# Low half of the first-layer expert weights built by an accumulating DMA instead of a Pool subtraction

A Trainium2 kernel in raw Bass, reviewed for correctness before it was run.

## The reference

~~~python
import numpy as np
import jax
import jax.numpy as jnp
def _softmax(x, axis=-1):
    return jax.nn.softmax(x, axis=axis)
def _gelu(x):
    return jax.nn.gelu(x, approximate=True)
def _silu(x):
    return jax.nn.silu(x)
def _sigmoid(x):
    return jax.nn.sigmoid(x)
def _layernorm(x, axis=-1, eps=1e-05):
    m = jnp.mean(x, axis=axis, keepdims=True)
    v = jnp.var(x, axis=axis, keepdims=True)
    return (x - m) / jnp.sqrt(v + eps)
def _scatter_add(tgt, idx, src, axis=0):
    return tgt.at[idx].add(src)
def _segment_sum(src, seg, n):
    return jax.ops.segment_sum(src, seg, n)
kernel_name = 'mk_macaron_d1_jaxref_r8_f65872'
def setup_inputs(seed: int=0):
    np.random.seed(seed)
    _w = jnp.asarray
    def _L0_attn_setup():
        import jax, jax.numpy as jnp
        import numpy as np
        HEADS = 8
        DIM_HEAD = 128
        ATTN_MATRIX_SCALE = 1.5
        SCALE = DIM_HEAD ** (-0.5)
        def _split_heads(t):
            b, n, _ = t.shape
            t = t.reshape(b, n, HEADS, DIM_HEAD)
            return t.transpose(2, 0, 1, 3).reshape(HEADS, b * n, DIM_HEAD)
        key = jax.random.key(seed)
        ks = jax.random.split(key, 7)
        b, n, m = (2, 256, 256)
        qd, cd, inner = (128, 96, HEADS * DIM_HEAD)
        x = jax.random.normal(ks[0], (b, n, qd), dtype=jnp.float32)
        context = jax.random.normal(ks[1], (b, m, cd), dtype=jnp.float32)
        Wq = jax.random.normal(ks[2], (qd, inner), dtype=jnp.float32) * qd ** (-0.5)
        Wk = jax.random.normal(ks[3], (cd, inner), dtype=jnp.float32) * cd ** (-0.5)
        Wv = jax.random.normal(ks[4], (cd, inner), dtype=jnp.float32) * cd ** (-0.5)
        Wout = jax.random.normal(ks[5], (inner, qd), dtype=jnp.float32) * inner ** (-0.5)
        bout = jnp.zeros((qd,), dtype=jnp.float32)
        return {'x': x, 'context': context, 'Wq': Wq, 'Wk': Wk, 'Wv': Wv, 'Wout': Wout, 'bout': bout}
    _L0_attn_in = _L0_attn_setup()
    def _L0_ffn_setup():
        import jax, jax.numpy as jnp
        import numpy as np
        D_MODEL = 128
        D_FF = 512
        NUM_EXPERTS = 8
        key = jax.random.key(seed)
        ks = jax.random.split(key, 8)
        scale_in = 1.0 / np.sqrt(D_MODEL)
        scale_ff = 1.0 / np.sqrt(D_FF)
        x = jax.random.normal(ks[0], (4, 256, D_MODEL), dtype=jnp.float32)
        gate_w = jax.random.uniform(ks[1], (NUM_EXPERTS, D_MODEL), jnp.float32, -scale_in, scale_in)
        gate_b = jax.random.uniform(ks[2], (NUM_EXPERTS,), jnp.float32, -scale_in, scale_in)
        expert_bias = jnp.zeros((NUM_EXPERTS,), dtype=jnp.float32)
        w1 = jax.random.uniform(ks[3], (NUM_EXPERTS, D_MODEL, D_FF), jnp.float32, -scale_in, scale_in)
        b1 = jax.random.uniform(ks[4], (NUM_EXPERTS, D_FF), jnp.float32, -scale_in, scale_in)
        w2 = jax.random.uniform(ks[5], (NUM_EXPERTS, D_FF, D_MODEL), jnp.float32, -scale_ff, scale_ff)
        b2 = jax.random.uniform(ks[6], (NUM_EXPERTS, D_MODEL), jnp.float32, -scale_ff, scale_ff)
        return {'x': x, 'gate_w': gate_w, 'gate_b': gate_b, 'expert_bias': expert_bias, 'w1': w1, 'b1': b1, 'w2': w2, 'b2': b2}
    _L0_ffn_in = _L0_ffn_setup()
    _d = {'L0_attn_x': _L0_attn_in['x'], 'L0_attn_context': _L0_attn_in['context'], 'L0_attn_Wq': _L0_attn_in['Wq'], 'L0_attn_Wk': _L0_attn_in['Wk'], 'L0_attn_Wv': _L0_attn_in['Wv'], 'L0_attn_Wout': _L0_attn_in['Wout'], 'L0_attn_bout': _L0_attn_in['bout'], 'L0_ffn_gate_w': _L0_ffn_in['gate_w'], 'L0_ffn_gate_b': _L0_ffn_in['gate_b'], 'L0_ffn_expert_bias': _L0_ffn_in['expert_bias'], 'L0_ffn_w1': _L0_ffn_in['w1'], 'L0_ffn_b1': _L0_ffn_in['b1'], 'L0_ffn_w2': _L0_ffn_in['w2'], 'L0_ffn_b2': _L0_ffn_in['b2']}
    _x0 = _d['L0_attn_x']
    _d['L0_attn_x'] = jax.random.normal(jax.random.fold_in(jax.random.key(seed), 1), (16, 256, 128), dtype=_x0.dtype)
    del _x0
    return _d
def reference(L0_attn_x, L0_attn_context, L0_attn_Wq, L0_attn_Wk, L0_attn_Wv, L0_attn_Wout, L0_attn_bout, L0_ffn_gate_w, L0_ffn_gate_b, L0_ffn_expert_bias, L0_ffn_w1, L0_ffn_b1, L0_ffn_w2, L0_ffn_b2):
    def _L0_attn_ref(x, context, Wq, Wk, Wv, Wout, bout):
        import jax, jax.numpy as jnp
        import numpy as np
        HEADS = 8
        DIM_HEAD = 128
        ATTN_MATRIX_SCALE = 1.5
        SCALE = DIM_HEAD ** (-0.5)
        def _split_heads(t):
            b, n, _ = t.shape
            t = t.reshape(b, n, HEADS, DIM_HEAD)
            return t.transpose(2, 0, 1, 3).reshape(HEADS, b * n, DIM_HEAD)
        b, n, _ = x.shape
        qh = _split_heads(jnp.einsum('bnq,qi->bni', x, Wq))
        kh = _split_heads(jnp.einsum('bmc,ci->bmi', context, Wk))
        vh = _split_heads(jnp.einsum('bmc,ci->bmi', context, Wv))
        sim = jnp.einsum('hid,hjd->hij', qh, kh) * SCALE
        mean = jnp.mean(sim, axis=-1, keepdims=True)
        sim = (sim - mean) * ATTN_MATRIX_SCALE + mean
        attn = jax.nn.softmax(sim, axis=-1)
        out = jnp.einsum('hij,hjd->hid', attn, vh)
        out = out.reshape(HEADS, b, n, DIM_HEAD).transpose(1, 2, 0, 3)
        out = out.reshape(b, n, HEADS * DIM_HEAD)
        return jnp.einsum('bni,iq->bnq', out, Wout) + bout
    def _L0_ffn_ref(x, gate_w, gate_b, expert_bias, w1, b1, w2, b2):
        import jax, jax.numpy as jnp
        import numpy as np
        D_MODEL = 128
        D_FF = 512
        NUM_EXPERTS = 8
        gate_logits = jnp.einsum('bsd,ed->bse', x, gate_w) + gate_b + expert_bias
        top_idx = jnp.argmax(gate_logits, axis=-1)
        out = jnp.zeros_like(x)
        for e in range(NUM_EXPERTS):
            mask = (top_idx == e)[..., None].astype(x.dtype)
            h = jax.nn.relu(jnp.einsum('bsd,df->bsf', x, w1[e]) + b1[e])
            y = jnp.einsum('bsf,fd->bsd', h, w2[e]) + b2[e]
            out = out + mask * y
        return out
    x = L0_attn_x
    x = x + 0.5 * _L0_ffn_ref(_layernorm(x, axis=-1), L0_ffn_gate_w, L0_ffn_gate_b, L0_ffn_expert_bias, L0_ffn_w1, L0_ffn_b1, L0_ffn_w2, L0_ffn_b2)
    x = x + _L0_attn_ref(_layernorm(x, axis=-1), L0_attn_context, L0_attn_Wq, L0_attn_Wk, L0_attn_Wv, L0_attn_Wout, L0_attn_bout)
    x = x + 0.5 * _L0_ffn_ref(_layernorm(x, axis=-1), L0_ffn_gate_w, L0_ffn_gate_b, L0_ffn_expert_bias, L0_ffn_w1, L0_ffn_b1, L0_ffn_w2, L0_ffn_b2)
    return x
_drawn_inputs = setup_inputs
def setup_inputs(seed=0):
    import zlib
    import numpy as np
    out = dict(_drawn_inputs(seed))
    spreads = {'L0_attn_bout': (0.0, 0.1), 'L0_ffn_expert_bias': (0.0, 0.1)}
    factors = {}
    for name, (base, spread) in spreads.items():
        noise = np.random.default_rng([zlib.crc32(name.encode()), seed]).standard_normal(out[name].shape)
        drawn = base * np.exp(spread * noise) if base else spread * noise
        out[name] = jnp.asarray(drawn.astype(out[name].dtype))
    for name, factor in factors.items():
        out[name] = (out[name] * factor).astype(out[name].dtype)
    return out
~~~

## The kernel before

This version passed the check below.

Parts that the change does not touch are left out, as marked.

~~~python
import concourse.bass as bass
from concourse import mybir
from contextlib import ExitStack
P = 128
EPS = 1e-05
def macaron_kernel(nc, x, context, Wq, Wk, Wv, Wout, bout, gate_w, gate_b, expert_bias, w1, b1, w2, b2, out):
    fp32, f32r, i32, bf16, fp16 = (mybir.dt.float32, mybir.dt.float32r, mybir.dt.int32, mybir.dt.bfloat16,
                                   mybir.dt.float16)
    ALU = mybir.AluOpType
    ACT = mybir.ActivationFunctionType
    AX = mybir.AxisListType
    ds = bass.ds
    N = x.shape[0] * x.shape[1]
    D = x.shape[2]
    T = N // P
    KEYS = context.shape[0] * context.shape[1]
    KC = KEYS // P
    C = context.shape[2]
    H = Wq.shape[1] // D
    SCALE = float(D) ** -0.5
    SHARPEN = 1.5
    E, F = w1.shape[0], w1.shape[2]
    FC = F // P
    SLOTS = T + E - 1
    G = 4
    NG = T // G
    CH = 8
    NCH = T // CH
    HALF = T // 2
    ROW = D + 3
    SHIFT, RSTD, ID = D, D + 1, D + 2
    R = 12
    x_rows = x.rearrange("b n d -> (b n) d").rearrange("(p t) d -> p t d", t=T)
    out_rows = out.rearrange("b n d -> (b n) d")
    xs = nc.dram_tensor("x_stats", [N, ROW], fp32, kind="Internal").ap()
    xs_rows = xs.rearrange("(p t) w -> p t w", t=T)
    x1 = nc.dram_tensor("x1_packed", [N + P, ROW], fp32, kind="Internal").ap()
    REGION = T + 1
    EMPTY = SLOTS - T
    slots = nc.dram_tensor("slots", [(E * REGION + EMPTY) * P, ROW], fp32, kind="Internal").ap()
    slot_tiles = slots.rearrange("(j p) w -> p j w", p=P)
    ctx = ExitStack()
    with ctx:
        def sb(name, shape, dt, where=ctx):
            return where.enter_context(nc.sbuf_tensor(name, shape, dt))
        def sem(name):
            return ctx.enter_context(nc.semaphore(name))
        ROWS = sb("rows", [P, T, ROW], fp32)
        W1H = sb("w1_hi", [P, E, F], f32r)
        W1L = sb("w1_lo", [P, E, F], f32r)
        W2HL = sb("w2_hi_lo", [P, E, FC, 2, D], f32r)
        MH = sb("m_hi", [P, H, KEYS], f32r)
        ML = sb("m_lo", [P, H, KEYS], f32r)
        VWH = sb("vw_hi", [P, H, KC, D], f32r)
        VWL = sb("vw_lo", [P, H, KC, D], f32r)
        XN = sb("xn", [P, G, D], fp32)
        XNT = sb("xnT_or_oT", [P, G * P], fp32)
        XS = sb("slot_rows", [P, R, ROW], fp32)
        IDN = sb("ident", [P, P], fp32)
        BEFORE = sb("before", [P, P], bf16)
        ONES = sb("ones", [P, P], bf16)
        FILL = sb("fill", [P, ROW], fp32)
        NHALF = sb("nhalf", [P, CH], fp32)
        GWT = sb("gate_wT", [P, E], fp32)
        GBEB = sb("gate_b_expert_b", [P, E], fp32)
        BO = sb("bout", [P, 1], fp32)
        PREF = sb("pref", [P, E], fp32)
        TIDX = sb("tile_index", [P, SLOTS], fp32)
        BN = [sb(f"bn{k}", [P, G, 6], fp32) for k in range(2)]
        MV = sb("mean_var", [P, G, 2], fp32)
        VE = sb("var_eps", [P, G], fp32)
        RS = sb("rstd", [P, G], fp32)
        SH = sb("shift", [P, G], fp32)
        LG = sb("logits", [P, G, E], fp32)
        MX = sb("row_max", [P, G], fp32)
        OH = [sb(f"onehot{k}", [P, E, 1 + G], bf16) for k in range(2)]
        BASE = sb("region_base", [P, E, G], bf16)
        BASER = sb("region_row", [P, E], fp32)
        WRK = sb("route_work", [P, E, G], fp32)
        POSF = sb("pos_f", [P, G], fp32)
        POS = [sb(f"pos{k}", [P, G], i32) for k in range(2)]
        CNT = sb("counts", [P, 4, E], fp32)
        CNTI = sb("counts_int", [P, 2, E], i32)
        TAIL = sb("region_tail", [P, E], i32)
        ET = sb("expert_of_tile", [P, SLOTS], i32)
        TB = sb("block_of_tile", [P, SLOTS], i32)
        ISLOT = sb("row_of_slot", [P, SLOTS], i32)
        DOFF = sb("packed_row_of_tile", [P, SLOTS], i32)
        ETF = sb("tile_f", [P, SLOTS], fp32)
        SEL = sb("sel", [P, SLOTS, E], fp32)
        ONF = sb("ones_f", [P, 1], fp32)
        NM = sb("neg_max", [P, 4], fp32)
        SU = sb("row_sum", [P, 4], fp32)
        RI = sb("row_inv", [P, 4], fp32)
        with ExitStack() as prep:
            WQR = sb("wq", [P, H, D], fp32, prep)
            WKR = sb("wk", [C, H, D], fp32, prep)
            WVR = sb("wv", [C, H, D], fp32, prep)
            WOR = sb("wout", [P, H, D], fp32, prep)
            CTX = sb("ctx", [P, KC, C], fp32, prep)
            CTXT = sb("ctxT", [C, KEYS], fp32, prep)
            CM = sb("ctx_mean", [C, 2], fp32, prep)
            CTXK = sb("ctxT_sharp", [C, KEYS], fp32, prep)
            WT = sb("wqT_wkT_wvT", [P, P + 2 * C], fp32, prep)
            WW = sb("wk_wqT_and_wv_wout", [C, 2, D], fp32, prep)
            GWR = sb("gate_w", [E, D], fp32, prep)
            GM = sb("gate_w_mean", [E, 2], fp32, prep)
            GB = sb("gate_b", [P, E], fp32, prep)
            EB = sb("expert_bias", [P, E], fp32, prep)
            BN0 = sb("bn_first", [P, CH, 6], fp32, prep)
            OHA = sb("onehot_first", [P, T, E], bf16, prep)
            SUMS = sb("onehot_sums", [P, 2, E], bf16, prep)
            LG0 = sb("logits_first", [P, HALF, E], fp32, prep)
            MX0 = sb("row_max_first", [P, HALF], fp32, prep)
            WRK0 = sb("route_work_first", [P, HALF, E], fp32, prep)
            RANK = sb("rank", [P, HALF], fp32, prep)
            RNI = sb("rank_int", [P, 2, HALF], i32, prep)
            LOF = sb("rank_low", [P, T], fp32, prep)
            HIF = sb("rank_high_rows", [P, T], fp32, prep)
            SWT = sb("start_by_tile", [P, T, E], fp32, prep)
            SIDX = sb("slot_of_row", [P, T], fp32, prep)
            IOT = sb("iota_h", [P, P], fp16, prep)
            VAL = sb("row_code", [P, T], fp32, prep)
            OHLX = sb("onehot_low_rest", [P, CH, P], fp16, prep)
            ISF = sb("row_of_slot_f", [P, 3, SLOTS], fp32, prep)
            WRAW = sb("w_raw", [P, E, F], fp32, prep)
        with ExitStack() as ffn:
            B1 = sb("b1", [P, E, F], fp32, ffn)
            B2 = sb("b2", [P, E, D], fp32, ffn)
            XSN = sb("slot_xn", [P, 2, D], fp32, ffn)
            XTH = sb("slot_xT_hi", [P, 2, P], f32r, ffn)
            XTL = sb("slot_xT_lo", [P, 2, P], f32r, ffn)
            HB = sb("h", [P, 3, F], fp32, ffn)
            HTH = sb("hT_hi", [P, 2, FC * P], f32r, ffn)
            HTL = sb("hT_lo", [P, 2, FC * P], f32r, ffn)
            YT = sb("y_lo_half", [P, 2, D], fp32, ffn)
        with ExitStack() as att:
            AXH = sb("xT_hi", [P, 2, G * P], f32r, att)
            AXL = sb("xT_lo", [P, 2, G * P], f32r, att)
            PR = sb("probs", [P, 4, KEYS], fp32, att)
            PTH = sb("probsT_hi", [P, 2, KC, G * P], f32r, att)
            PTL = sb("probsT_lo", [P, 2, KC, G * P], f32r, att)
        XTC = [XN[:, :, :].rearrange("p g d -> p (g d)"), XNT[:, :]]
        OHS = [a.bitcast(fp16)[:, 0:CH * SLOTS].rearrange("p (t j) -> p t j", t=CH) for a in XTC]
        OHL = [XS[:, :, :].rearrange("p r w -> p (r w)").bitcast(fp16)[:, c * CH * P:(c + 1) * CH * P]
               .rearrange("p (t q) -> p t q", t=CH) for c in range(NCH - 1)] + [OHLX[:, :, :]]
        BK = [ctx.enter_context(nc.psum_tensor(f"bank{i}", [P, 512], fp32)) for i in range(8)]
        x_in = [sem(f"x_in{k}") for k in range(NCH)]
        small_in, bout_in, ctx_in = sem("small_in"), sem("bout_in"), sem("ctx_in")
        attw_in = [sem(f"attw_in{k}") for k in range(2)]
        w_in = [sem(f"w1_then_w2_in{e}") for e in range(E)]
        xs_out = sem("x_stats_out")
        memsets, consts_ready, fill_ready = sem("memsets"), sem("consts_ready"), sem("fill_ready")
        gw_step, gate_ps, gate_ready = sem("gate_bias_and_weights"), sem("gate_ps"), sem("gate_ready")
        w1_hi, w1_lo, w2_hi, w2_lo = sem("w1_hi"), sem("w1_lo"), sem("w2_hi"), sem("w2_lo")
        ctxT_ps, ctxT_ready, ctx_mean, ctxK_ready = (sem("ctxT_ps"), sem("ctxT_ready"), sem("ctx_mean_ready"),
                                                    sem("ctxT_sharp_ready"))
        wT_ps, wT_ready, ww_ps, ww_ready = sem("wT_ps"), sem("wT_ready"), sem("ww_ps"), sem("ww_ready")
        m_ps, vw_ps = sem("m_ps"), sem("vw_ps")
        m_hi, m_lo = sem("m_hi"), sem("m_lo")
        vw_hi, vw_lo = sem("vw_hi"), sem("vw_lo")
        pool_passed, dve_passed = sem("pool_passed"), sem("dve_passed")
        x_bn, x_agg, x_ve, x_rstd, x_shift = (sem("x_bn"), sem("x_mean_var"), sem("x_var_eps"), sem("x_rstd"),
                                              sem("x_shift"))
        x_T, xT_kept, x_logits = sem("x_T"), sem("xT_kept"), sem("x_logits")
        pick_step, picked, sums_ready = sem("pick_step"), sem("picked"), sem("sums_ready")
        rank0_ps, rank0_step, low_ready = sem("rank0_ps"), sem("rank0_step"), sem("onehot_low_ready")
        place_step, place_ready, place_ps, islot_ready = (sem("place_step"), sem("place_ready"), sem("place_ps"),
                                                          sem("row_of_slot_ready"))
        packed_ready = sem("packed_row_ready")
        ln_bn, ln_agg, ln_ve, ln_rstd, ln_shift, ln_xn, ln_T = (
            sem(n) for n in ("ln_bn", "ln_agg", "ln_ve", "ln_rstd", "ln_shift", "ln_xn", "ln_T"))
        xn_first = sem("xn_first_half")
        x2_bn, x2_agg, x2_ve, x2_rstd, x2_shift = (sem("x2_bn"), sem("x2_mean_var"), sem("x2_var_eps"),
                                                   sem("x2_rstd"), sem("x2_shift"))
        x2_T, x2T_kept, x2_logits = sem("x2_T"), sem("x2T_kept"), sem("x2_logits")
        onehot_step, onehot_ready, sum_ready = sem("onehot_step"), sem("onehot_ready"), sem("sum_ready")
        rank_ps, ranked, pos_step, pos_ready = sem("rank_ps"), sem("ranked"), sem("pos_step"), sem("pos_ready")
        sorted_rows = [sem(f"sorted_rows{k}") for k in range(2)]
        total_ps = sem("total_ps")
        table_step = [sem(f"table_step{r}") for r in range(2)]
        routed = sem("routed")
        tail_ready, tail_filled = sem("tail_ready"), sem("tail_filled")
        b1_in = sem("b1_in")
        b2_in = sem("b2_in")
        bias_half = sem("bias_half")
        slot_in = [sem(f"slot_in{k}") for k in range(R)]
        x1_out = sem("x1_out")
        pool_moved = [sem(f"slot_gathered_then_scattered{k}") for k in range(R)]
        s_xn, s_xT, s_xhi, s_xlo, s_h, s_hb, s_hT, s_hhi, s_hlo, s_y, s_yhi, s_ylo, s_fin, s_xb = (
            sem(n) for n in
            ("slot_xn_ready", "slot_xT_ps", "slot_xT_hi_ready", "slot_xT_lo_ready", "h_ps", "h_ready", "hT_ps",
             "hT_hi_ready", "hT_lo_ready", "y_ps", "y_hi_added", "y_lo_half", "slot_done", "x_b2_ready"))
        s_close = sem("closing_slot_done")
        x1_in = [sem("x1_first"), sem("x1_rest")]
        xT_hi, xT_lo = sem("xT_hi_ready"), sem("xT_lo_ready")
        scores, neg_max, probs, row_inv, normed = (sem("scores"), sem("neg_max_ready"), sem("probs_ready"),
                                                   sem("row_inv_ready"), sem("probs_normed"))
        pT_ps, pT_hi, pT_lo, av = sem("probsT_ps"), sem("probsT_hi_ready"), sem("probsT_lo_ready"), sem("av_done")
        o_kept, oT_ps, x2_ready = sem("o_kept"), sem("oT_ps"), sem("x2_ready")
        block = ctx.enter_context(nc.Block())
        HG = H * G
        UNITS = NG * HG
        LAG_T, LAG_AV = 3, 8
        XT_BANK, LOGIT_BANK, WT_BANK, WW_BANK = [0, 1], [2, 3], 4, 5
        M_BANK = [6, 6, 6, 1, 6, 1, 6, 1]
        VW_BANK = [7, 7, 7, 0, 7, 0, 7, 0]
        LOGITS, RANKS0, RANKS, TOTALS = 0, P, 0, 64
        TOTAL_BANK, PLACE_BANK, RANK_BANK = 2, 3, 7
        def rounds(slot):
            for n in range(UNITS + LAG_AV):
                slot(n)
        def unit(u):
            return 0 <= u < UNITS
        def after(n, s, back):
# ... lines 216 to 222 left out
        CLOSE = SLOTS - 5
# ... lines 224 to 240 left out
        def fill_tails(eng, experts_):
            eng.wait_ge(tail_ready, 1)
            for e in experts_:
                row = register_of(eng, TAIL[0:1, e:e + 1], E * REGION * P - P)
                eng.dma_start(slots[ds(row, P), :], FILL[:, :]).then_inc(tail_filled, 16)
        def apart(eng, passed):
            eng.sem_inc(passed, 1)
        def tiles_of_group(g):
            return range(G * g, G * g + G)
        @block.sync
        def _(sp):
            def load_x(c):
                sp.dma_start(ROWS[:, CH * c:CH * c + CH, 0:D], x_rows[:, CH * c:CH * c + CH, :]).then_inc(x_in[c], 16)
            def load_w1(e):
                sp.dma_start(WRAW[:, e, :], w1[e]).then_inc(w_in[e], 16)
            def load_w2(e):
                sp.wait_ge(w1_lo, e + 1)
                sp.dma_start(WRAW[:, e, :].rearrange("p (c d) -> p c d", c=FC),
                             w2[e].rearrange("(c p) d -> p c d", p=P)).then_inc(w_in[e], 16)
            def load_biases(r):
# ... lines 261 to 317 left out
            sp.wait_ge(av, UNITS)
            load_biases(1)
            fill_tails(sp, range(0, E, 2))
            sp.wait_ge(routed, 2)
            sp.wait_ge(tail_filled, 16 * (E + 1))
            for k in range(2):
                sp.wait_ge(sorted_rows[k], 16 * T // 2)
            def load(m):
                if not live(m, 0):
                    return
                block_ = register_of(sp, TB[0:1, m:m + 1], E * REGION + EMPTY - 1)
                if m >= R:
                    sp.wait_ge(pool_moved[m % R], 16 * (users(m % R) + m // R))
                sp.dma_start(XS[:, m % R:m % R + 1, :], slot_tiles[:, ds(block_, 1), :])\
                    .then_inc(slot_in[m % R], 16)
            tiles(load, 0)
            for k in range(R):
                sp.wait_ge(pool_moved[k], 16 * 2 * users(k))
        @block.gpsimd
        def _(pool):
            pool.memset(IDN[:, :], 0.0).then_inc(memsets, 1)
            pool.memset(NHALF[:, :], -0.5).then_inc(memsets, 1)
            pool.wait_ge(memsets, 1)
            pool.affine_select(out=IDN[:, :], in_=IDN[:, :], compare_op=ALU.not_equal, fill=1.0, base=0,
                               pattern=[[-1, P]], channel_multiplier=1).then_inc(consts_ready, 1)
            pool.memset(BEFORE[:, :], 0.0).then_inc(memsets, 1)
            pool.memset(FILL[:, :], 0.0).then_inc(memsets, 1)
            pool.memset(ONES[:, :], 1.0)
            pool.memset(ONF[:, :], 1.0)
            pool.memset(OH[0][:, :, 0:1], 0.0)
            pool.memset(XS[:, R - 1, :], 0.0)
            pool.iota(ROWS[:, :, ID].bitcast(i32), pattern=[[1, T]], base=0, channel_multiplier=T)
            pool.wait_ge(memsets, 4)
            pool.affine_select(out=BEFORE[:, :], in_=BEFORE[:, :], compare_op=ALU.is_ge, fill=1.0, base=0,
                               pattern=[[-1, P]], channel_multiplier=1)
            pool.iota(PREF[:, :], pattern=[[-1, E]], base=E, channel_multiplier=0,
                      allow_small_or_imprecise_dtypes=True)
            pool.iota(IOT[:, :], pattern=[[1, P]], base=0, channel_multiplier=0,
                      allow_small_or_imprecise_dtypes=True)
            pool.iota(VAL[:, :], pattern=[[1, T]], base=-N // 2, channel_multiplier=T,
                      allow_small_or_imprecise_dtypes=True).then_inc(consts_ready, 1)
            def consts_of_second_routing():
                pool.iota(BASE[:, :, :], pattern=[[REGION, E], [0, G]], base=0, channel_multiplier=0,
                          allow_small_or_imprecise_dtypes=True)
                pool.iota(BASER[:, :], pattern=[[REGION * P, E]], base=0, channel_multiplier=0,
                          allow_small_or_imprecise_dtypes=True)
                pool.iota(TIDX[:, :], pattern=[[1, SLOTS]], base=0, channel_multiplier=0,
                          allow_small_or_imprecise_dtypes=True).then_inc(consts_ready, 1)
                pool.iota(FILL[:, ID:ID + 1].bitcast(i32), pattern=[[0, 1]], base=N, channel_multiplier=0)\
                    .then_inc(fill_ready, 1)
            for c in range(NCH):
                own = slice(CH * c, CH * c + CH)
                pool.wait_ge(x_ve, c + 1)
                apart(pool, pool_passed)
                pool.tensor_tensor(ROWS[:, own, RSTD], ROWS[:, own, RSTD], NHALF[:, :], ALU.pow).then_inc(x_rstd, 1)
                if c == 0:
                    consts_of_second_routing()
            for e in range(E):
                pool.wait_ge(w1_hi, e + 1)
                apart(pool, pool_passed)
                pool.tensor_tensor(W1L[:, e, :], WRAW[:, e, :], W1H[:, e, :].bitcast(fp32), ALU.subtract)\
                    .then_inc(w1_lo, 1)
            def gather(j):
                if j >= SLOTS:
                    return
                if j == 0:
                    pool.wait_ge(islot_ready, 1)
                    pool.wait_ge(xs_out, 16 * NCH)
                if j >= R:
                    pool.wait_ge(x1_out, 16 * (j - R + 1))
                apart(pool, pool_passed)
                pool.indirect_dma_start(XS[:, j % R, :], None, xs, bass.IndirectOffsetOnAxis(
                    ap=ISLOT[:, j:j + 1], axis=0), bounds_check=N - 1, oob_is_err=False)\
                    .then_inc(pool_moved[j % R], 16)
            def add_low(r, j):
                pool.wait_ge(s_yhi, SLOTS * r + j + 1)
                pool.wait_ge(s_ylo, SLOTS * r + j + 1)
                apart(pool, pool_passed)
                if j < CLOSE:
                    pool.tensor_tensor(XS[:, j % R, 0:D], XS[:, j % R, 0:D], YT[:, j % 2, :], ALU.add)\
                        .then_inc(s_fin, 1)
            def ln_power(job):
                pool.wait_ge(ln_ve, job + 1)
                apart(pool, pool_passed)
                pool.tensor_tensor(RS[:, :], VE[:, :], NHALF[:, 0:G], ALU.pow).then_inc(ln_rstd, 1)
            LEAD = 7
            for j in range(LEAD):
                gather(j)
            for j in range(SLOTS):
                gather(j + LEAD)
                add_low(0, j)
                if j == CLOSE - 1:
                    ln_power(0)
            def x2_power(g):
                own = slice(G * g, G * g + G)
                pool.wait_ge(x2_ve, g + 1)
                apart(pool, pool_passed)
                pool.tensor_tensor(ROWS[:, own, RSTD], ROWS[:, own, RSTD], NHALF[:, 0:G], ALU.pow)\
                    .then_inc(x2_rstd, 1)
            def sort_tile(g, i):
                if i == 0:
                    pool.wait_ge(pos_ready, g + 1)
                    pool.wait_ge(x2_shift, g + 1)
                    apart(pool, pool_passed)
                pool.indirect_dma_start(slots, bass.IndirectOffsetOnAxis(ap=POS[g % 2][:, i:i + 1], axis=0),
                                        ROWS[:, G * g + i, :], None).then_inc(sorted_rows[g % 2], 16)
            def slot(n):
                if n and unit(n - 1):
                    u = n - 1
                    pool.wait_ge(row_inv, u + 1)
                    apart(pool, pool_passed)
                    pool.tensor_scalar(PR[:, u % 4, :], PR[:, u % 4, :], RI[:, u % 4:u % 4 + 1], 1.0,
                                       ALU.mult, ALU.mult).then_inc(normed, 1)
                for g in ahead(n, 12):
                    ln_power(g)
                for i in range(G):
                    for g in after(n, 6 + 2 * i, 2):
                        sort_tile(g, i)
                for g in after(n, 28, 1):
                    x2_power(g)
            rounds(slot)
            for i in range(1, G):
                sort_tile(NG - 2, i)
            x2_power(NG - 1)
            for i in range(G):
                sort_tile(NG - 1, i)
            def step(m):
                if live(m, 5):
                    j = m - 5
                    add_low(1, j)
                    wait_rows(pool, 1, j)
                    apart(pool, pool_passed)
                    pool.indirect_dma_start(
                        out_rows, bass.IndirectOffsetOnAxis(ap=XS[:, j % R, ID:ID + 1].bitcast(i32), axis=0),
                        XS[:, j % R, 0:D], None, bounds_check=N - 1, oob_is_err=False).then_inc(pool_moved[j % R], 16)
            tiles(step, 5)
        @block.scalar
        def _(act):
            act.dma_start(GWR[:, :], gate_w).then_inc(small_in, 16)
            act.dma_start(GB[:, :], gate_b.partition_broadcast(P)).then_inc(small_in, 16)
            act.dma_start(EB[:, :], expert_bias.partition_broadcast(P)).then_inc(small_in, 16)
            act.dma_start(CTX[:, :, :], context.rearrange("b m c -> (b m) c").rearrange("(k p) c -> p k c", p=P))\
                .then_inc(ctx_in, 16)
            first = slice(0, H // 2)
            act.dma_start(WKR[:, first, :], Wk.rearrange("c (h q) -> c h q", h=H)[:, first, :]).then_inc(attw_in[0], 16)
            act.dma_start(WVR[:, first, :], Wv.rearrange("c (h q) -> c h q", h=H)[:, first, :]).then_inc(attw_in[0], 16)
            act.dma_start(BO[:, :], bout.rearrange("(d a) -> d a", a=1)).then_inc(bout_in, 16)
            def xT_keep(q):
                act.wait_ge(x_T, q + 1)
                if q >= 2:
                    act.wait_ge(x_logits, q - 1)
                act.activation(XTC[q % 2], BK[XT_BANK[q % 2]][:, :], ACT.Copy).then_inc(xT_kept, 1)
            def wT_evac(h):
                act.wait_ge(wT_ps, h + 1)
                if h:
                    act.wait_ge(ww_ps, h)
                act.activation(WT[:, :], BK[WT_BANK][:, 0:P + 2 * C], ACT.Copy).then_inc(wT_ready, 1)
            def ww_evac(h):
                act.wait_ge(ww_ps, h + 1)
                if h:
                    act.wait_ge(m_ps, h)
                    act.wait_ge(vw_ps, h)
                act.activation(WW[:, :, :].rearrange("c s d -> c (s d)"), BK[WW_BANK][0:C, 0:2 * D], ACT.Copy)\
                    .then_inc(ww_ready, 1)
            def products(h):
                act.wait_ge(m_ps, h + 1)
                act.activation(MH[:, h, :], BK[M_BANK[h]][:, :], ACT.Copy).then_inc(m_hi, 1)
                act.wait_ge(vw_ps, h + 1)
                act.activation(VWH[:, h, :, :].rearrange("p c d -> p (c d)"), BK[VW_BANK[h]][:, :], ACT.Copy)\
                    .then_inc(vw_hi, 1)
            def w1_high(e):
                act.wait_ge(w_in[e], 16)
                act.activation(W1H[:, e, :], WRAW[:, e, :], ACT.Copy).then_inc(w1_hi, 1)
            def w2_high(e):
                act.wait_ge(w_in[e], 32)
                act.activation(W2HL[:, e, :, 0, :], WRAW[:, e, :].rearrange("p (c d) -> p c d", c=FC), ACT.Copy)\
                    .then_inc(w2_hi, 1)
            act.wait_ge(consts_ready, 1)
            act.activation(SU[:, :], IDN[:, 0:4], ACT.Copy)
            xT_keep(0)
            xT_keep(1)
            act.wait_ge(ctxT_ps, 1)
            act.activation(CTXT[:, :], BK[M_BANK[0]][0:C, :], ACT.Copy, accum_out=CM[:, 0:1]).then_inc(ctxT_ready, 1)
            act.wait_ge(ctx_mean, 1)
            act.activation(CTXK[:, :], CTXT[:, :], ACT.Identity, bias=CM[:, 1:2], scale=SHARPEN * SCALE)\
                .then_inc(ctxK_ready, 1)
            wT_evac(0)
            ww_evac(0)
            wT_evac(1)
            for s in range(H):
                products(s)
                if s + 1 < H:
                    ww_evac(s + 1)
                if s < 2:
                    xT_keep(2 * s + 2)
                    xT_keep(2 * s + 3)
                if s == 1:
                    xT_keep(6)
                    xT_keep(7)
                if s + 2 < H:
                    wT_evac(s + 2)
                if 2 <= s < 6:
                    w1_high(2 * s - 4)
                    w1_high(2 * s - 3)
                if s >= 6:
                    w2_high(2 * s - 12)
                    w2_high(2 * s - 11)
            for e in range(4, E):
                w2_high(e)
            def ln_norm(job, tiles_):
                act.wait_ge(ln_shift, job + 1)
                if job:
                    act.wait_ge(ln_T, job)
                for i in tiles_:
                    last = act.activation(XN[:, i, :], ROWS[:, G * job + i, 0:D], ACT.Identity, bias=SH[:, i:i + 1],
                                          scale=RS[:, i:i + 1])
                if i == G - 1:
                    last.then_inc(ln_xn, 1)
            def ln_keep(job, bank):
                act.wait_ge(ln_T, job + 1)
                act.activation(AXH[:, job % 2, :], BK[bank][:, :], ACT.Copy).then_inc(xT_hi, 1)
            def experts(r):
                def slot_norm(m):
                    act.wait_ge((slot_in if r else pool_moved)[m % R], 16 * (m // R + 1))
                    if m >= 2:
                        act.wait_ge(s_xT, SLOTS * r + m - 1)
                    act.activation(XSN[:, m % 2, :], XS[:, m % R, 0:D], ACT.Identity,
                                   bias=XS[:, m % R, SHIFT:SHIFT + 1], scale=XS[:, m % R, RSTD:RSTD + 1])\
                        .then_inc(s_xn, 1)
                def step(m):
                    if live(m, 5):
                        j = m - 5
                        act.wait_ge(s_y, SLOTS * r + j + 1)
                        if j >= 2:
                            wait_rows(act, r, j - 2)
                        act.activation(YT[:, j % 2, :], BK[6 + j % 2][:, D:2 * D], ACT.Copy, scale=0.5)\
                            .then_inc(s_ylo, 1)
                    if live(m, 3):
# ... lines 556 to 562 left out
                    if live(m, 0):
                        act.wait_ge(s_xT, SLOTS * r + m + 1)
                        if m >= 2:
                            act.wait_ge(s_h, SLOTS * r + m - 1)
                        act.activation(XTH[:, m % 2, :], BK[m % 2][:, 0:P], ACT.Copy).then_inc(s_xhi, 1)
                    if live(m, -1):
                        slot_norm(m + 1)
# ... lines 570 to 579 left out
            def slot(n):
# ... lines 581 to 586 left out
                if unit(n - LAG_T):
# ... lines 588 to 593 left out
                    act.activation(PTH[:, (u // G) % 2, :, (u % G) * P:(u % G + 1) * P],
                                   BK[2 + u % 2][:, :].rearrange("p (c q) -> p c q", c=KC), ACT.Copy)\
                        .then_inc(pT_hi, 1)
                for i in range(G):
# ... lines 598 to 612 left out
            def x2T_evac(g):
                act.wait_ge(x2_T, g + 1)
                act.wait_ge(oT_ps, g + 1)
                act.activation(XNT[:, :], BK[7][:, :], ACT.Copy).then_inc(x2T_kept, 1)
            rounds(slot)
            o_evac(NG - 1)
# ... lines 619 to 621 left out
        def _(dve):
# ... lines 623 to 678 left out
            def split_ranks(hf):
# ... lines 680 to 692 left out
                dve.wait_ge(rank0_step, done + 5)
                v.tensor_tensor(HIF[:, own], RANK[:, :], LOF[:, own], ALU.subtract)
            def low_onehots(c):
                for i in range(CH):
# ... lines 697 to 725 left out
            def places():
                dve.wait_ge(total_ps, 1)
                count_tiles(0, total0)
                step, count = table_step[0], table_count[0]
                link(v.tensor_tensor(starts, ends, tiles_of, ALU.subtract), step, count)
                link(v.tensor_tensor(SWT[:, :, :], OHA[:, :, :], starts.unsqueeze(1).to_broadcast([P, T, E]), ALU.mult),
                     step, count)
# ... lines 733 to 753 left out
            def packed_rows():
                step, count = table_step[0], table_count[0]
                link(v.tensor_scalar(spare, tiles_of, float(P), None, ALU.mult), step, count)
                link(v.tensor_tensor(spare, spare, total0, ALU.subtract), step, count)
                link(v.tensor_tensor(SEL[:, :, :], SEL[:, :, :], per_tile(spare), ALU.mult), step, count)
                dve.wait_ge(routed, 1)
                link(v.tensor_reduce(ETF[:, :], SEL[:, :, :], AX.X, ALU.add), step, count)
                link(v.scalar_tensor_tensor(out=ETF[:, :], in0=TIDX[:, :], scalar=float(P), in1=ETF[:, :],
                                            op0=ALU.mult, op1=ALU.subtract), step, count)
                v.tensor_scalar(DOFF[:, :], ETF[:, :], float(N), None, ALU.min).then_inc(packed_ready, 1)
            def blocks_of_tiles():
# ... lines 765 to 773 left out
            def w2_low(e):
                dve.wait_ge(w2_hi, e + 1)
                v.tensor_tensor(W2HL[:, e, :, 1, :], WRAW[:, e, :].rearrange("p (c d) -> p c d", c=FC),
                                W2HL[:, e, :, 0, :].bitcast(fp32), ALU.subtract).then_inc(w2_lo, 1)
            def head(h):
                dve.wait_ge(m_hi, h + 1)
                v.tensor_tensor(ML[:, h, :], BK[M_BANK[h]][:, :], MH[:, h, :].bitcast(fp32), ALU.subtract)\
                    .then_inc(m_lo, 1)
                dve.wait_ge(vw_hi, h + 1)
                v.tensor_tensor(VWL[:, h, :, :].rearrange("p c d -> p (c d)"), BK[VW_BANK[h]][:, :],
                                VWH[:, h, :, :].rearrange("p c d -> p (c d)").bitcast(fp32), ALU.subtract)\
                    .then_inc(vw_lo, 1)
            gate_weights()
# ... lines 787 to 857 left out
            def xT_low(job, bank, cols):
                dve.wait_ge(xT_hi, job + 1)
                last = v.tensor_tensor(AXL[:, job % 2, cols], BK[bank][:, cols], AXH[:, job % 2, cols].bitcast(fp32),
                                       ALU.subtract)
                if cols.stop == G * P:
                    last.then_inc(xT_lo, 1)
            def experts(r):
                def step(m):
# ... lines 866 to 890 left out
                    if live(m, 3):
                        j = m - 3
                        dve.wait_ge(s_hhi, SLOTS * r + j + 1)
                        v.scalar_tensor_tensor(out=HTL[:, j % 2, :], in0=BK[4 + j % 2][:, :], scalar=0.0,
                                               in1=HTH[:, j % 2, :].bitcast(fp32), op0=ALU.max,
                                               op1=ALU.subtract).then_inc(s_hlo, 1)
                    if live(m, 0):
                        dve.wait_ge(s_xhi, SLOTS * r + m + 1)
                        v.tensor_tensor(XTL[:, m % 2, :], BK[m % 2][:, 0:P], XTH[:, m % 2, :].bitcast(fp32),
                                        ALU.subtract).then_inc(s_xlo, 1)
                    if r == 0 and m < 3:
                        w2_low(2 * m + 2)
# ... lines 903 to 933 left out
            CHAIN = 6
# ... lines 935 to 983 left out
            def slot(n):
# ... lines 985 to 988 left out
                if unit(n - LAG_T - 1):
# ... lines 990 to 992 left out
                    v.tensor_tensor(PTL[at], BK[2 + u % 2][:, :].rearrange("p (c q) -> p c q", c=KC),
                                    PTH[at].bitcast(fp32), ALU.subtract).then_inc(pT_lo, 1)
                if unit(n - 1):
                    u = n - 1
# ... lines 997 to 1036 left out
        def _(pe):
# ... lines 1038 to 1090 left out
            def experts(r):
                def step(m):
# ... lines 1093 to 1119 left out
                    if live(m, 1):
                        j = m - 1
                        pe.wait_ge(s_xlo, SLOTS * r + j + 1)
                        three(BK[2 + j % 2][:, :].unsqueeze(1), XTH[:, j % 2, :], XTL[:, j % 2, :],
                              W1H[:, ds(e1, 1), :], W1L[:, ds(e1, 1), :], True, True).then_inc(s_h, 1)
                    if r == 0 and m == SLOTS + 2:
                        pe.wait_ge(xn_first, 1)
# ... lines 1127 to 1199 left out
            pe.wait_ge(m_lo, H)
            pe.wait_ge(w1_lo, E)
            pe.wait_ge(vw_lo, H)
            pe.wait_ge(routed, 1)
# ... lines 1204 to 1288 left out
_INS = ["L0_attn_x", "L0_attn_context", "L0_attn_Wq", "L0_attn_Wk", "L0_attn_Wv", "L0_attn_Wout", "L0_attn_bout",
        "L0_ffn_gate_w", "L0_ffn_gate_b", "L0_ffn_expert_bias", "L0_ffn_w1", "L0_ffn_b1", "L0_ffn_w2", "L0_ffn_b2"]
def kernel(**inputs):
# ... lines 1292 to 1297 left out
    for name in _INS:
        a = _np.ascontiguousarray(inputs[name])
        arrays[f"in_{name}"] = a
        args.append(nc.dram_tensor(f"in_{name}", a.shape, _mybir.dt.from_np(a.dtype), kind="ExternalInput").ap())
    shape = tuple(inputs["L0_attn_x"].shape)
    out = nc.dram_tensor("out_0", shape, _mybir.dt.float32, kind="ExternalOutput").ap()
# ... lines 1304 to 1307 left out
~~~

## The change

The change takes the `W1L = w1 - W1H` subtraction off the Pool engine's compute path. The scalar engine rounds the raw weights into `W1H` and writes `-W1H` into `W1L`. A Pool-issued DMA with `accum_op=ALU.add` then adds `w1[e]` from DRAM, leaving the residual in `W1L`. All eight transfers are issued first, and a second loop collects their completions and publishes them through `w1_lo` for the weight reloads and the matmuls.

~~~diff
--- before.py
+++ after.py
@@ -151,8 +151,10 @@
         w_in = [sem(f"w1_then_w2_in{e}") for e in range(E)]
         xs_out = sem("x_stats_out")
         memsets, consts_ready, fill_ready = sem("memsets"), sem("consts_ready"), sem("fill_ready")
         gw_step, gate_ps, gate_ready = sem("gate_bias_and_weights"), sem("gate_ps"), sem("gate_ready")
+        w1_acc = [sem(f"w1_acc{e}") for e in range(2)] * 4
+        w1_neg = sem("w1_neg")
         w1_hi, w1_lo, w2_hi, w2_lo = sem("w1_hi"), sem("w1_lo"), sem("w2_hi"), sem("w2_lo")
         ctxT_ps, ctxT_ready, ctx_mean, ctxK_ready = (sem("ctxT_ps"), sem("ctxT_ready"), sem("ctx_mean_ready"),
                                                     sem("ctxT_sharp_ready"))
         wT_ps, wT_ready, ww_ps, ww_ready = sem("wT_ps"), sem("wT_ready"), sem("ww_ps"), sem("ww_ready")
@@ -374,10 +376,13 @@
                     consts_of_second_routing()
             for e in range(E):
                 pool.wait_ge(w1_hi, e + 1)
                 apart(pool, pool_passed)
-                pool.tensor_tensor(W1L[:, e, :], WRAW[:, e, :], W1H[:, e, :].bitcast(fp32), ALU.subtract)\
-                    .then_inc(w1_lo, 1)
+                pool.dma_start(W1L[:, e, :], w1[e], accum_op=ALU.add).then_inc(w1_acc[e], 16)
+            for e in range(E):
+                pool.wait_ge(w1_acc[e], 16)
+                apart(pool, pool_passed)
+                pool.sem_inc(w1_lo, 1)
             def gather(j):
                 if j >= SLOTS:
                     return
                 if j == 0:
@@ -486,9 +491,11 @@
                 act.activation(VWH[:, h, :, :].rearrange("p c d -> p (c d)"), BK[VW_BANK[h]][:, :], ACT.Copy)\
                     .then_inc(vw_hi, 1)
             def w1_high(e):
                 act.wait_ge(w_in[e], 16)
-                act.activation(W1H[:, e, :], WRAW[:, e, :], ACT.Copy).then_inc(w1_hi, 1)
+                act.activation(W1H[:, e, :], WRAW[:, e, :], ACT.Copy).then_inc(w1_neg, 1)
+                act.wait_ge(w1_neg, e + 1)
+                act.activation(W1L[:, e, :], W1H[:, e, :].bitcast(fp32), ACT.Copy, scale=-1.0).then_inc(w1_hi, 1)
             def w2_high(e):
                 act.wait_ge(w_in[e], 32)
                 act.activation(W2HL[:, e, :, 0, :], WRAW[:, e, :].rearrange("p (c d) -> p c d", c=FC), ACT.Copy)\
                     .then_inc(w2_hi, 1)
~~~

## The check

The check is the build for the chip, then a run in the instruction-level simulator with its race detector on. The run must end, and the outputs must be finite and agree with the reference within bounds. The ways it can end:

A. it passes
B. a data race: two accesses to the same memory (SBUF, PSUM or DRAM) that nothing orders, a PSUM bank conflict among them
C. a semaphore race: a wait that different increments can meet, or an increment or clear that is not ordered with a wait and can change what the wait sees
D. deadlock or hang: instructions wait on each other for ever, whether the build finds the cycle, the simulator stops, or the run times out
E. NaN or inf turns up in an output or on the way
F. wrong values: finite, but they differ from the reference by more than the check allows
G. a read of memory that was never written or still holds another tile's data, or an access out of bounds
H. the build refuses the kernel: no space, an operand or instruction that the hardware rules do not allow, or a check of the builder such as low-precision accumulation
I. the chip stops the program with an error

## The review, before the run

**Completion semaphores of the accumulating DMAs (least trusted).** `w1_acc = [sem(f"w1_acc{e}") for e in range(2)] * 4` has eight entries but only two semaphores. Experts 0, 2, 4 and 6 share one; experts 1, 3, 5 and 7 share the other. Each DMA does `.then_inc(w1_acc[e], 16)`, so each semaphore climbs to 64.

The collecting loop waits `pool.wait_ge(w1_acc[e], 16)` for every `e`, never 32, 48 or 64. The issue loop runs through all eight experts before the first wait. It is held only by `w1_hi`, which says nothing about DMA completion.

At the wait for `e = 0`, four transfers may be in flight on that semaphore. Sixteen can come from expert 0, from expert 2, or from parts of several. The Trainium skill, "DMA: Bandwidth & Descriptors", says a DMA's engines post their increments independently, that DMAs on one queue are not ordered at completion, and that two in flight on one semaphore can satisfy a wait early. Nothing in the change orders expert 2's increment against the wait meant for expert 0.

**Consequence for `W1L`.** For `e >= 2` the wait is already met by an earlier transfer. `w1_lo` can therefore reach 8 after one completion per semaphore, with six transfers possibly outstanding. `pe.wait_ge(w1_lo, E)` then no longer covers the DMA writes to `W1L[:, 2:8, :]`, which the matmul reads as `W1L[:, ds(e1, 1), :]`. The ambiguous Pool wait comes earlier in the run. Raising the thresholds to `16 * (e // 2 + 1)` would not cure it while the transfers overlap; one semaphore per expert would, if the kernel can allocate that many.

**ACT chain.** `W1H` is written, `w1_neg` is incremented, and `act.wait_ge(w1_neg, e + 1)` precedes the negation. `w1_high` is called for 0 to 7 in order, so the counts match. `w1_hi` now rises on the negation's completion, and Pool waits `w1_hi >= e + 1` before it issues the accumulate. The write of `-W1H` and the DMA's read-modify-write are ordered.

**`WRAW` reuse.** `load_w2` overwrites `WRAW[:, e, :]` after `w1_lo >= e + 1`. The new DMA reads `w1` from DRAM, so the only remaining reader of the first load is the `W1H` activation. It precedes `w1_neg`, `w1_hi`, and hence `w1_lo`. Safe.

**Overlap of destinations.** The eight accumulates write disjoint `W1L[:, e, :]` slices, so they do not lose each other's additions.

**Progress.** `w1_lo` now starts only after `w1_hi` reaches 8. ACT finishes `w1_high(7)` at `s = 5` and first needs a second weight load in `w2_high(0)` at `s = 6`, so ACT closes no cycle. A hang would need SP to place a `load_w2` ahead of some `load_w1`. `WRAW` has a slot per expert, so nothing forces that order.

**Build rules.** The accumulate is issued from Pool, the queue that permits accumulation and casting. The transfer is fp32 into float32r, so it combines a cast with an accumulate. The builder could refuse that combination; this is the second risk. Three semaphores are added on top of roughly 150; the core has 256, of which some are reserved.

**Numerics.** `-W1H` is exact in float32r, and adding fp32 `w1` gives the old residual if rounding follows the addition. If the source were rounded first, the residual would vanish and the hi/lo split would lose its precision. This matters only after the race.

**Uninitialised reads.** `W1L` is fully written by the negation before the accumulate reads it.

Chances: A 5%, B 10%, C 60%, D 3%, E 1%, F 4%, G 1%, H 15%, I 1%.

Forecast: C

## The result

The version failed with a semaphore race.

~~~text
SemaphoreRace: Pool (I-794) waits for semaphore $124 w1_acc0 >= 16, which can be met by Pool (I-771) (incremented it to 16) and also by Pool (I-789) (incremented it to 64): on hardware the wait may pass after either.
~~~

## The repair

A later version passed the same check. Against the failing version:

~~~diff
--- before.py
+++ after.py
@@ -146,19 +146,19 @@
                .rearrange("p (t q) -> p t q", t=CH) for c in range(NCH - 1)] + [OHLX[:, :, :]]
         BK = [ctx.enter_context(nc.psum_tensor(f"bank{i}", [P, 512], fp32)) for i in range(8)]
         x_in = [sem(f"x_in{k}") for k in range(NCH)]
         small_in, bout_in, ctx_in = sem("small_in"), sem("bout_in"), sem("ctx_in")
         attw_in = [sem(f"attw_in{k}") for k in range(2)]
         w_in = [sem(f"w1_then_w2_in{e}") for e in range(E)]
         xs_out = sem("x_stats_out")
         memsets, consts_ready, fill_ready = sem("memsets"), sem("consts_ready"), sem("fill_ready")
         gw_step, gate_ps, gate_ready = sem("gate_bias_and_weights"), sem("gate_ps"), sem("gate_ready")
-        w1_acc = [sem(f"w1_acc{e}") for e in range(2)] * 4
+        w1_acc = sem("w1_acc")
         w1_neg = sem("w1_neg")
         w1_hi, w1_lo, w2_hi, w2_lo = sem("w1_hi"), sem("w1_lo"), sem("w2_hi"), sem("w2_lo")
         ctxT_ps, ctxT_ready, ctx_mean, ctxK_ready = (sem("ctxT_ps"), sem("ctxT_ready"), sem("ctx_mean_ready"),
                                                     sem("ctxT_sharp_ready"))
         wT_ps, wT_ready, ww_ps, ww_ready = sem("wT_ps"), sem("wT_ready"), sem("ww_ps"), sem("ww_ready")
         m_ps, vw_ps = sem("m_ps"), sem("vw_ps")
         m_hi, m_lo = sem("m_hi"), sem("m_lo")
         vw_hi, vw_lo = sem("vw_hi"), sem("vw_lo")
         pool_passed, dve_passed = sem("pool_passed"), sem("dve_passed")
@@ -371,23 +371,22 @@
                 own = slice(CH * c, CH * c + CH)
                 pool.wait_ge(x_ve, c + 1)
                 apart(pool, pool_passed)
                 pool.tensor_tensor(ROWS[:, own, RSTD], ROWS[:, own, RSTD], NHALF[:, :], ALU.pow).then_inc(x_rstd, 1)
                 if c == 0:
                     consts_of_second_routing()
             for e in range(E):
                 pool.wait_ge(w1_hi, e + 1)
                 apart(pool, pool_passed)
-                pool.dma_start(W1L[:, e, :], w1[e], accum_op=ALU.add).then_inc(w1_acc[e], 16)
-            for e in range(E):
-                pool.wait_ge(w1_acc[e], 16)
-                apart(pool, pool_passed)
-                pool.sem_inc(w1_lo, 1)
+                pool.dma_start(W1L[:, e, :], w1[e], accum_op=ALU.add).then_inc(w1_acc, 16)
+            pool.wait_ge(w1_acc, 16 * E)
+            apart(pool, pool_passed)
+            pool.sem_inc(w1_lo, E)
             def gather(j):
                 if j >= SLOTS:
                     return
                 if j == 0:
                     pool.wait_ge(islot_ready, 1)
                     pool.wait_ge(xs_out, 16 * NCH)
                 if j >= R:
                     pool.wait_ge(x1_out, 16 * (j - R + 1))
                 apart(pool, pool_passed)
~~~

## Why

**The fault.** Three lines make it together.

`w1_acc = [sem(f"w1_acc{e}") for e in range(2)] * 4` gives eight list entries but two semaphores. Entries 0, 2, 4 and 6 are `w1_acc0`, and entries 1, 3, 5 and 7 are `w1_acc1`.

The first loop issues all eight transfers, each with `.then_inc(w1_acc[e], 16)`. Before each issue it waits only on `w1_hi`, which ACT raises, and never on an earlier transfer.

The second loop then waits `pool.wait_ge(w1_acc[e], 16)`, with the same threshold for every expert.

**The arithmetic of the message.** Four transfers raise `w1_acc0` by 16 each, so it ends at 64. The message gives exactly these ends: one instruction "incremented it to 16" and another "incremented it to 64".

The instruction numbers fit. An issue trip has three Pool instructions: the wait, the increment in `apart`, and the DMA. From I-771 to I-789 is 18, or six trips, which is expert 0 to expert 6 if each call is one numbered instruction. Expert 7's DMA would be I-792 and the wait for `e = 0` I-793, so I-794 falls in the first trip of the second loop. Whether the tool names the wait itself or the instruction that carries it is not settled, and nothing rests on it.

All four increments may be outstanding when Pool reaches that wait. Nothing orders expert 6's increment after it, or expert 0's before expert 6's. Passing a wait for 16 therefore does not say whose transfer has landed, which is the tool's objection.

The later waits are weaker still. Once `w1_acc0` and `w1_acc1` have each reached 16, the waits for `e = 2` to `e = 7` are already met. Pool can then raise `w1_lo` to 8 with two transfers counted and six uncounted. That would let `pe.wait_ge(w1_lo, E)` pass before `W1L` is complete. The message reports the semaphore race and no data race.

**The repair.** Three edits work together:

- `w1_acc = sem("w1_acc")` makes one counter for all eight transfers.
- `pool.wait_ge(w1_acc, 16 * E)` waits for 128, the sum of every increment the semaphore receives. It can be met only when all eight transfers have completed, in whatever order they do.
- `pool.sem_inc(w1_lo, E)` publishes all eight experts after that wait. It replaces the eight single increments, so `pe.wait_ge(w1_lo, E)` and each `sp.wait_ge(w1_lo, e + 1)` can still be met.

This is a cure and not a silencing of the check: a wait for the full total no longer needs to know which transfer finished first. The cost is that no `load_w2` may start until the last accumulate has landed.

The first loop's `dma_start` with `accum_op=ALU.add` stays, apart from the semaphore's name, as do the ACT lines that write `-W1H`. The accumulating DMA and its arithmetic were therefore not at fault under this check.

**Not settled.** Keeping two semaphores and waiting for 64 on each should follow the same logic, as would giving each expert its own semaphore if the kernel can allocate that many; neither was run. Whether the failing version would have given wrong numbers is not shown either.

## On a chip

Whether it would do harm on a chip is not shown: the Trainium skill's "DMA: Bandwidth & Descriptors" says that two DMAs in flight on one semaphore can let a wait pass before the data has landed, with stale data observed on trn2. By the code, `pe.wait_ge(w1_lo, E)` could then pass while `W1L` slices still lack the added `w1`. Whether the later `pe.wait_ge(routed, 1)` would usually hide this by time is not shown.

## The review in hindsight

The review was right. The deciding step was to expand the list: "eight entries but only two semaphores". It then counted each semaphore to 64 and noticed that "The issue loop runs through all eight experts before the first wait." It also put the ambiguous wait earlier in the run than the matmul's reads of `W1L`, which matches what the tool reported.

It warned that `16 * (e // 2 + 1)` would not cure the overlap, which holds for the intermediate thresholds. It offered one semaphore per expert and did not mention the other cure, a single wait for the full total, which the repair uses. That is an omission rather than an error.

Its second risk, that the builder might refuse an accumulate from fp32 into float32r, is closed by the result. The failing version got as far as a semaphore check on Pool's wait, and the repaired version passed with the same transfer. The concern about rounding before the addition did not make the repaired version fail this check; the pass alone does not show in which order the rounding and the addition happen.

## What to carry to other kernels

When a compute instruction is replaced by DMAs, count how many transfers can be in flight on each semaphore when its wait is reached, and expand any list of semaphores built by repetition to see which entries are the same object. If several are in flight together, an intermediate threshold does not identify any one of them. In the repaired version a single wait for the sum of all increments passed the check; the skill page recommends one semaphore per in-flight slot.
